# A change to a kernel

A Trainium2 kernel in Tile for eight cores. Each change is traced through the code before it is run; then its result is given, and at the end why.

## The inputs

From the reference program:

~~~python
kernel_name = 'mk_adj_resnorm_d2_adj_r2_12ec9a'
~~~

The reference program's inputs, by name, type and shape, before any split over the cores:

~~~text
x: bfloat16 [4096, 128]
adj: bfloat16 [4096, 4096]
L0_gnn_gcn_w: bfloat16 [128, 128]
L0_gnn_gcn_b: bfloat16 [128]
L0_gnn_ln_g: bfloat16 [128]
L0_gnn_ln_b: bfloat16 [128]
L0_gnn_w_in: bfloat16 [128, 512]
L0_gnn_conv_w: bfloat16 [256, 4]
L0_gnn_conv_b: bfloat16 [256]
L0_gnn_w_xp: bfloat16 [256, 40]
L0_gnn_w_dt: bfloat16 [8, 256]
L0_gnn_b_dt: bfloat16 [256]
L0_gnn_A_log: bfloat16 [256, 16]
L0_gnn_D_skip: bfloat16 [256]
L0_gnn_w_out: bfloat16 [256, 128]
L1_gnn_x2: bfloat16 [4096, 128]
L1_gnn_eps1: bfloat16 [1]
L1_gnn_eps2: bfloat16 [1]
L1_gnn_W1: bfloat16 [3, 128, 128]
L1_gnn_b1: bfloat16 [3, 128]
L1_gnn_W2: bfloat16 [3, 128, 128]
L1_gnn_b2: bfloat16 [3, 128]
L1_gnn_Wm: bfloat16 [128, 256]
L1_gnn_bm: bfloat16 [128]
~~~

## The kernel

This version passes the check below. Lines that stand in the diff are not repeated here, as marked.

~~~python
import numpy as np
from concourse import bass, mybir
dt = mybir.dt
BF, F32 = dt.bfloat16, dt.float32
ACT = mybir.ActivationFunctionType
OP = mybir.AluOpType
G = [list(range(8))]
# ... lines 8 to 13 stand in the diff
    ins = {n: t[tuple(slice(None) for _ in t.shape)] for n, t in ins.items()}
    V, S, P, T, Y = nc.vector, nc.scalar, nc.gpsimd, nc.tensor, nc.sync
    tabn = np.ones((8, 128, 1), np.float32)
    tabn[0] = 0.0
    table = nc.inline_tensor(tabn)
    with (
        tc.sbuf_pool(name="cst", bufs=1) as cst,
        tc.sbuf_pool(name="big", bufs=1) as big,
        tc.sbuf_pool(name="rot", bufs=2) as rot,
        tc.psum_pool(name="pw", bufs=3) as pw,
        tc.psum_pool(name="pe", bufs=2) as pe,
        tc.psum_pool(name="pb", bufs=2) as pb_,
        tc.psum_pool(name="py", bufs=1) as py_,
    ):
        def psw(shape=(128, 512), dtype=F32):
            return pw.tile(list(shape), dtype, tag="w", name="w")
        def rt_(shape, dtype, tag, bufs=2):
            return rot.tile(list(shape), dtype, tag=tag, name=tag, bufs=bufs)
        rcv = [big.tile([128, 8, 96], BF, name=f"rcv{k}") for k in range(NCH)]
        yr = [big.tile([128, 8, 32], BF, name=f"yr{k}") for k in range(NCH)]
        x1all = [big.tile([128, 8, 128], BF, name=f"x1all{k}") for k in range(NCH)]
        fin = [big.tile([128, 8, 256], BF, name=f"fin{i}") for i in range(2)]
        shared = [t[:] for t in rcv + yr + x1all + fin]
        with tc.collective(replica_groups=G, shared_outs=shared, sems=14) as cc:
            sem = list(cc.sems)
            def send(o, i, rearrange=None, repeat=None):
                s = sem.pop()
                inc = cc.remote_dma_broadcast_einops(o, i, remote_sem=s, rearrange=rearrange, repeat=repeat)
                cc.wait_inc(s, inc, acquire=[o])
            S.preload_act_table_set("natural_log_exp_and_others")
            ones = cst.tile([128, 128], BF, name="ones")
            V.memset(ones[:], 1.0)
            ident = cst.tile([128, 128], BF, name="ident")
            P.affine_select(out=ident[:], in_=ones[:], pattern=[[1, 128]], compare_op=OP.is_equal,
                            fill=0.0, base=0, channel_multiplier=-1)
            pid = Y.partition_id()
            pidg = P.partition_id()
            adjv = ins["adj"].rearrange("(k r) j -> k r j", k=NCH)
            adjr = [big.tile([128, 4096], BF, name=f"adjr{k}") for k in range(NCH)]
            adjh = big.tile([12, 4096], BF, name="adjh")
            x_sb = big.tile([128, 32, 128], BF, name="x_sb")
            x2_sb = big.tile([128, 32, 128], BF, name="x2_sb")
            Y.dma_start(out=adjr[0][:], in_=ins["adj"][bass.ds(pid * 128, 128), :])
            for k in range(NCH):
                Y.dma_start(out=adjh[3 * k:3 * k + 3, :], in_=ins["adj"][bass.ds((pid * 128 + (1024 * k + 4093) % 4096) % 4096, 3), :])
            xv = ins["x"].rearrange("(b p) d -> p b d", p=128)
            for i in range(2):
                Y.dma_start(out=x_sb[:, 16 * i:16 * i + 16, :], in_=xv[:, 16 * i:16 * i + 16, :])
            def ld(name, shape, src, eng, dtype=BF, **kw):
                t = cst.tile(list(shape), dtype, name=name)
                eng.dma_start(out=t[:], in_=src, **kw)
                return t
            row = lambda n: ins[n].rearrange("(o k) -> o k", o=1)
            col = lambda n: ins[n].rearrange("(p o) -> p o", o=1)
            pv = cst.tile([128, 16], BF, name="pv")
            gcn_w = ld("gcn_w", [128, 128], ins["L0_gnn_gcn_w"][:, :], S)
            w_in = ld("w_in", [128, 512], ins["L0_gnn_w_in"][:, :], S)
            P.dma_start(out=pv[:, 0:1], in_=col("L0_gnn_gcn_b"))
            P.dma_start(out=pv[:, 1:2], in_=col("L0_gnn_ln_g"))
            P.dma_start(out=pv[:, 2:3], in_=col("L0_gnn_ln_b"))
            convwb = ld("convwb", [128, 256, 4], ins["L0_gnn_conv_w"].partition_broadcast(128), P)
            w_xp = ld("w_xp", [128, 2, 40], ins["L0_gnn_w_xp"].rearrange("(h p) k -> p h k", p=128), P)
            w_dt = ld("w_dt", [8, 256], ins["L0_gnn_w_dt"][:, :], P)
            mk = ld("mk", [128, 1], table[bass.ds(pidg, 1), :, :].rearrange("o p k -> (o p) k"), P, dtype=F32)
            alog = ld("alog", [32, 16], ins["L0_gnn_A_log"].rearrange("(s c) n -> s c n", s=8)[bass.ds(pidg, 1), :, :].rearrange("o c n -> (o c) n"), P)
            convb = ld("convb", [1, 256], row("L0_gnn_conv_b"), P)
            brow = cst.tile([1, 288], BF, name="brow")
            V.memset(brow[:, 256:288], 0.0)
            P.dma_start(out=brow[:, 0:256], in_=row("L0_gnn_b_dt"))
            for k in range(1, NCH):
                Y.dma_start(out=adjr[k][:], in_=ins["adj"][bass.ds(pid * 128 + 1024 * k, 128), :])
            Dbc = ld("Dbc", [128, 256], ins["L0_gnn_D_skip"].partition_broadcast(128), Y)
            w_out = ld("w_out", [128, 2, 128], ins["L0_gnn_w_out"].rearrange("(h p) k -> p h k", p=128), Y)
            xown = ld("xown", [128, NCH, 128], ins["x"].rearrange("(k r) d -> k r d", k=NCH)[:, bass.ds(pid * 128, 128), :].rearrange("k p d -> p k d"), Y)
            bmb = ld("bmb", [128, 128], ins["L1_gnn_bm"].partition_broadcast(128), Y)
            W1 = ld("W1", [128, 3, 128], ins["L1_gnn_W1"].rearrange("l e d -> e l d"), Y)
            W2 = ld("W2", [128, 3, 128], ins["L1_gnn_W2"].rearrange("l e d -> e l d"), Y)
            Wm = ld("Wm", [128, 256], ins["L1_gnn_Wm"][:, :], Y)
            pv2 = cst.tile([128, 8], BF, name="pv2")
            for i in range(3):
                Y.dma_start(out=pv2[:, 2 + i:3 + i], in_=ins["L1_gnn_b1"][i, :].rearrange("(p o) -> p o", o=1))
                Y.dma_start(out=pv2[:, 5 + i:6 + i], in_=ins["L1_gnn_b2"][i, :].rearrange("(p o) -> p o", o=1))
            Y.dma_start(out=pv2[:, 0:1], in_=ins["L1_gnn_eps1"].partition_broadcast(128))
            Y.dma_start(out=pv2[:, 1:2], in_=ins["L1_gnn_eps2"].partition_broadcast(128))
            cen = cst.tile([128, 128], BF, name="cen")
            V.tensor_scalar(out=cen[:], in0=ident[:], scalar1=-1.0 / 128, scalar2=None, op0=OP.add)
            onesm = cst.tile([128, 128], BF, name="onesm")
            V.memset(onesm[:], 1.0 / 128)
            onef = cst.tile([128, 1], F32, name="onef")
            V.memset(onef[:], 1.0)
            epsb = cst.tile([128, 1], F32, name="epsb")
            V.memset(epsb[:], 1e-5)
            sel0 = cst.tile([128, 8], BF, name="sel0")
            sel = cst.tile([128, 8], BF, name="sel")
            P.affine_select(out=sel0[:], in_=ones[:, 0:8], pattern=[[-16, 8]], compare_op=OP.is_ge,
                            fill=0.0, base=0, channel_multiplier=1)
            P.affine_select(out=sel[:], in_=sel0[:], pattern=[[16, 8]], compare_op=OP.is_ge,
                            fill=0.0, base=15, channel_multiplier=-1)
            pvf = cst.tile([128, 3], F32, name="pvf")
            V.tensor_copy(out=pvf[:], in_=pv[:, 0:3])
            wc = cst.tile([128, 4, 256], BF, name="wc")
            for k in range(4):
                V.tensor_tensor(out=wc[:, k, :], in0=w_in[:, 0:256], in1=convwb[:, :, k], op=OP.mult)
            negA = cst.tile([32, 16], F32, name="negA")
            S.activation(out=negA[:], in_=alog[:], func=ACT.Exp)
            V.tensor_scalar(out=negA[:], in0=negA[:], scalar1=-1.0, scalar2=None, op0=OP.mult)
            selA = cst.tile([32, 4, 8, 16], BF, name="selA")
            P.affine_select(out=selA[:].rearrange("p g c n -> p (g c) n"), in_=negA[:].unsqueeze(1).to_broadcast([32, 32, 16]),
                            pattern=[[-1, 32], [0, 16]], compare_op=OP.is_equal, fill=0.0, base=0, channel_multiplier=1)
            selC = cst.tile([96, 8, 16], BF, name="selC")
            P.affine_select(out=selC[:], in_=ones[0:96, :].rearrange("p (c n) -> p c n", c=8), pattern=[[0, 8], [-1, 16]],
                            compare_op=OP.is_equal, fill=0.0, base=-80, channel_multiplier=1)
            W288 = cst.tile([128, 2, 288], BF, name="W288")
            wxT = cst.tile([8, 2, 128], BF, name="wxT")
            ps = psw([8, 2, 128], BF)
            for h in range(2):
                T.transpose(ps[:, h, :], w_xp[:, h, 0:8], ident[:])
            V.tensor_copy(out=wxT[:], in_=ps[:])
            ps = psw([128, 2, 256])
            for h in range(2):
                T.matmul(ps[:, h, :], lhsT=wxT[:, h, :], rhs=w_dt[:], start=True, stop=True)
            V.tensor_copy(out=W288[:, :, 0:256], in_=ps[:])
            V.tensor_copy(out=W288[:, :, 256:288], in_=w_xp[:, :, 8:40])
            adjT = big.tile([128, 32, NCH, 132], BF, name="adjT")
            uT = [big.tile([128, 256], BF, name=f"uT{k}") for k in range(NCH)]
            duT = [big.tile([128, 256], BF, name=f"duT{k}") for k in range(NCH)]
# ... lines 140 to 195 stand in the diff
                             stop=False, skip_group_check=True)
                for h in range(2):
                    for j in range(4):
# ... lines 199 to 381 stand in the diff
~~~

## The check

Each version is built for the chip and then run in the instruction-level simulator with its race detector on. The run must end, and the outputs must be finite and agree with the reference within bounds. A version can fail by a data race, a semaphore race, a deadlock, NaN or inf, wrong values, a read of memory that it has not written, or a refusal by the build. The simulator fills memory that was never written with NaN and refuses most reads of bytes that still belong to an earlier tile. Tile gives a tile its slot at its first write; tiles of one tag take their slots in the order in which the code first writes them, while other ready work may be reordered; a deadlock over slots is found when the kernel is built. The race detector takes semaphore waits and drains, with what follows from them, as order. Queue order serves between TensorE's matmuls and transposes, except in the row-tile case below; on another engine it does not order a compute instruction's write after an earlier compute instruction's read, whatever the distance. It also counts as data races, when nothing orders them, two engines on one PSUM bank and 32-partition quadrant, reads included; two matmuls from different row tiles of one tiling mode into one bank and quadrant; and two Pool instructions in which different Q7 cores both read or both write the same 16 partitions, the cores being counted from each operand's start partition. A wait on an engine's compute instruction covers its earlier compute instructions. Most reads of SBUF or PSUM bytes last written under another tensor's name are refused, padding included.

## Change 1, to the kernel above

~~~diff
--- before.py
+++ after.py
@@ -8,6 +8,85 @@
 NCH = 4
 def input_shard_spec():
     return {}
+class Plan:
+    def __init__(self, res, lat=0.17):
+        self.free = {"PE": 0.0, "ACT": 0.0, "DVE": 0.0, "POOL": 0.0}
+        self.tok = {}
+        self.res = {n: [0.0] * c for n, c in res.items()}
+        self.lat = lat
+        self.streams = []
+    def add(self, prio, gen, start=0.0):
+        st = {"p": prio, "g": gen, "t": start, "e": None}
+        st["n"] = next(gen, None)
+        if st["n"] is not None:
+            self.streams.append(st)
+    def est(self, st):
+        o = st["n"]
+        t = 0.0
+        for d in o.get("deps", ()):
+            if d not in self.tok:
+                return None
+            a, e = self.tok[d]
+            t = max(t, a, )
+        best = None
+        for r in o.get("acq", ()):
+            if not self.res[r]:
+                return None
+            t = max(t, self.res[r][0])
+        for i, (e, c) in enumerate(o["eng"]):
+            s = t
+            if o.get("chain", True):
+                s = max(s, st["t"] + (self.lat if st["e"] not in (None, e) else 0.0))
+            s = max(s, self.free[e])
+            f = s + c + o.get("pen", (0,) * 4)[i]
+            if best is None or f < best[0]:
+                best = (f, s, e, c)
+        return best
+    def run(self):
+        while self.streams:
+            cand = []
+            for st in self.streams:
+                b = self.est(st)
+                if b is not None:
+                    cand.append((b, st))
+            assert cand, [(st["n"], st["p"]) for st in self.streams]
+            s0 = min(b[1] for b, _ in cand)
+            e0 = next(b[2] for b, _ in cand if b[1] == s0)
+            b, st = min(((b, st) for b, st in cand if b[2] == e0 and b[1] <= s0 + 0.15),
+                        key=lambda x: (x[1]["p"], x[0][1]))
+            _, s, e, c = b
+            o = st["n"]
+            f = s + c
+            self.free[e] = f
+            st["t"], st["e"] = f, e
+            for r in o.get("acq", ()):
+                self.res[r].pop(0)
+            for r in o.get("rel", ()):
+                self.res[r].append(f + self.lat)
+                self.res[r].sort()
+            for t, extra in o.get("out", ()):
+                self.tok[t] = (f + self.lat + extra, e)
+            try:
+                st["n"] = st["g"].send(e)
+            except StopIteration:
+                self.streams.remove(st)
+def op(eng, cost=None, deps=(), out=(), acq=(), rel=(), chain=True, pen=None):
+    if isinstance(eng, str):
+        eng = [(eng, cost)]
+    if isinstance(out, str):
+        out = [(out, 0.0)]
+    one = lambda v: (v,) if isinstance(v, str) else tuple(v)
+    d = {"eng": eng, "deps": one(deps), "out": [(o, 0.0) if isinstance(o, str) else o for o in out],
+         "acq": one(acq), "rel": one(rel), "chain": chain}
+    if pen:
+        d["pen"] = pen
+    return d
+def mm(cols):
+    return max(0.03, cols * 0.00060)
+def ac(n, ptr=0, sb=0):
+    return 0.051 + n / 1200 + 0.042 * sb + 0.093 * ptr
+def dv(n, rate=1, ptr=0):
+    return (62 + n / rate) / 960 + 0.06 * ptr
 def kernel(tc, ins, outs):
     nc = tc.nc
     out = outs[0][:, :]
@@ -140,56 +219,86 @@
             szT = [big.tile([128, 256], BF, name=f"szT{k}") for k in range(NCH)]
             res = [big.tile([128, 128], F32, name=f"res{k}") for k in range(NCH)]
             hTs = [big.tile([128, 131], BF, name=f"hT{k}") for k in range(NCH)]
+            def both(o, i, e):
+                if e == "DVE":
+                    V.tensor_copy(out=o, in_=i)
+                else:
+                    S.activation(out=o, in_=i, func=ACT.Copy)
+            EV = lambda n: [("ACT", ac(n)), ("DVE", dv(n))]
             def transposes(k):
-                for g in range(4):
-                    ps = psw([128, 8, 128], BF)
-                    for j in range(8):
-                        b = g * 8 + j
-                        T.transpose(ps[:, j, :], adjr[k][:, b * 128:(b + 1) * 128], ident[:])
-                    dst = adjT[:, g * 8:(g + 1) * 8, k, 4:132]
-                    if k == 0 and g % 2 == 0:
-                        V.tensor_copy(out=dst, in_=ps[:])
-                    else:
-                        S.activation(out=dst, in_=ps[:], func=ACT.Copy)
+                ps = {}
+                def tp():
+                    for g in range(4):
+                        yield op("PE", mm(1024), deps=f"adj{k}", acq="w", out=f"tp{k}{g}", chain=False)
+                        ps[g] = psw([128, 8, 128], BF)
+                        for j in range(8):
+                            b = g * 8 + j
+                            T.transpose(ps[g][:, j, :], adjr[k][:, b * 128:(b + 1) * 128], ident[:])
+                def ev():
+                    for g in range(4):
+                        e = yield op(EV(1024), deps=f"tp{k}{g}", rel="w", out=f"adjT{k}{g}", chain=False, pen=(0, 0.0 if k == 0 else 1.5))
+                        both(adjT[:, g * 8:(g + 1) * 8, k, 4:132], ps[g][:], e)
+                return tp(), ev()
             def halos():
+                yield op("PE", 1.3, deps="halo", acq="w")
                 ps = psw([128, 32, 12], BF)
                 for b in range(32):
                     T.transpose(ps[:, b, :], adjh[:, b * 128:(b + 1) * 128], ident[0:12, 0:12])
+                yield op("DVE", dv(384), rel="w", out="halos")
                 V.tensor_copy(out=adjT[:, :, :, 1:4], in_=ps[:].rearrange("p b (k r) -> p b k r", k=NCH))
-            def silu(ps, o):
+            def silu(ps, o, deps=(), rel=(), out=()):
+                yield op("DVE", dv(256), deps=deps, rel=rel)
                 vc = rt_([128, 256], F32, "vc")
                 V.tensor_scalar(out=vc[:], in0=ps, scalar1=-40.0, scalar2=None, op0=OP.max)
+                yield op("ACT", 3 * ac(256, sb=1) + 0.2)
                 e = rt_([128, 256], F32, "ve")
                 S.activation(out=e[:], in_=vc[:], func=ACT.Exp, scale=-1.0)
                 S.activation(out=e[:], in_=e[:], func=ACT.Ln, bias=onef[:])
                 S.activation(out=e[:], in_=e[:], func=ACT.Exp, scale=-1.0)
+                yield op("DVE", dv(256), out=out)
                 V.tensor_tensor(out=o, in0=vc[:], in1=e[:], op=OP.mult)
             def front(k):
                 n = 131
+                yield op("PE", mm(16 * n), deps=["xa", f"adjT{k}0", f"adjT{k}1", "halos"], acq="w")
                 pa = psw()
-                for b in range(32):
-                    T.matmul(pa[:, 0:n], lhsT=x_sb[:, b, :], rhs=adjT[:, b, k, 1:132], start=(b == 0), stop=(b == 31))
+                for b in range(16):
+                    T.matmul(pa[:, 0:n], lhsT=x_sb[:, b, :], rhs=adjT[:, b, k, 1:132], start=(b == 0), stop=False)
+                yield op("PE", mm(16 * n), deps=["xb", f"adjT{k}2", f"adjT{k}3"])
+                for b in range(16, 32):
+                    T.matmul(pa[:, 0:n], lhsT=x_sb[:, b, :], rhs=adjT[:, b, k, 1:132], start=False, stop=(b == 31))
+                e = yield op(EV(n), rel="w", pen=(0.1, 0))
                 axs = rt_([128, 131], BF, "axs")
-                V.tensor_copy(out=axs[:], in_=pa[:, 0:n])
+                both(axs[:], pa[:, 0:n], e)
+                yield op("PE", mm(n), acq="w")
                 p2 = psw()
                 T.matmul(p2[:, 0:n], lhsT=gcn_w[:], rhs=axs[:], start=True, stop=True)
+                e = yield op([("ACT", ac(n, 1)), ("DVE", dv(n, 1, 1))], rel="w", pen=(0.1, 0))
                 hr = rt_([128, 131], BF, "hr")
-                V.tensor_scalar(out=hr[:], in0=p2[:, 0:n], scalar1=pvf[:, 0:1], scalar2=0.0, op0=OP.add, op1=OP.max)
+                if e == "DVE":
+                    V.tensor_scalar(out=hr[:], in0=p2[:, 0:n], scalar1=pvf[:, 0:1], scalar2=0.0, op0=OP.add, op1=OP.max)
+                else:
+                    S.activation(out=hr[:], in_=p2[:, 0:n], func=ACT.Relu, bias=pvf[:, 0:1])
+                yield op("PE", mm(n), acq="w")
                 p3 = psw()
                 T.matmul(p3[:, 0:n], lhsT=cen[:], rhs=hr[:], start=True, stop=True)
+                yield op("ACT", ac(n))
                 sq = rt_([128, 131], BF, "sq")
                 S.activation(out=sq[:], in_=p3[:, 0:n], func=ACT.Square)
+                yield op("PE", mm(n), acq="w")
                 p4 = psw()
                 T.matmul(p4[:, 0:n], lhsT=onesm[:], rhs=sq[:], start=True, stop=True)
+                yield op("ACT", 2 * ac(n, sb=1) + 0.1, rel="w")
                 rs = rt_([128, 131], F32, "rs")
                 S.activation(out=rs[:], in_=p4[:, 0:n], func=ACT.Ln, bias=epsb[:])
                 S.activation(out=rs[:], in_=rs[:], func=ACT.Exp, scale=-0.5)
+                yield op("DVE", dv(n, 1, 1) + dv(n, 4, 1) + (0.13 if k == 0 else 0), rel="w", out=f"hT{k}")
                 hn = rt_([128, 131], BF, "hn")
                 V.scalar_tensor_tensor(out=hn[:], in0=p3[:, 0:n], scalar=pvf[:, 1:2], in1=rs[:], op0=OP.mult, op1=OP.mult)
                 hT = hTs[k]
                 V.tensor_scalar(out=hT[:], in0=hn[:], scalar1=pvf[:, 2:3], scalar2=None, op0=OP.add)
                 if k == 0:
                     V.tensor_scalar(out=hT[:, 0:3], in0=hT[:, 0:3], scalar1=mk[:], scalar2=None, op0=OP.mult)
+                yield op("PE", mm(1300), acq="w")
                 px = psw([128, 2, 128])
                 for h in range(2):
                     T.matmul(px[:, h, :], lhsT=convb[:, h * 128:(h + 1) * 128], rhs=ones[0:1, :], start=(h == 0),
@@ -199,183 +308,288 @@
                         T.matmul(px[:, h, :], lhsT=wc[:, j, h * 128:(h + 1) * 128], rhs=hT[:, j:j + 128],
                                  start=False, stop=(j == 3), skip_group_check=True)
                 u = rt_([128, 2, 128], BF, "u")
-                silu(px[:].rearrange("p h t -> p (h t)"), u[:].rearrange("p h t -> p (h t)"))
+                yield from silu(px[:].rearrange("p h t -> p (h t)"), u[:].rearrange("p h t -> p (h t)"), rel="w")
+                yield op("PE", mm(900), acq="w")
                 pt = psw()
                 T.matmul(pt[:, 0:288], lhsT=ones[0:1, :], rhs=brow[:], start=True, stop=False)
                 for h in range(2):
                     T.matmul(pt[:, 0:288], lhsT=u[:, h, :], rhs=W288[:, h, :], start=False, stop=(h == 1))
+                snd = rt_([128, 8, 96], BF, "snd")
+                e = rt_([128, 256], F32, "se")
+                yield op("DVE", dv(256))
+                V.tensor_scalar(out=e[:], in0=pt[:, 0:256], scalar1=40.0, scalar2=None, op0=OP.min)
+                yield op("PE", mm(256), acq="w")
                 pu = psw([128, 2, 128], BF)
                 for h in range(2):
                     T.transpose(pu[:, h, :], u[:, h, :], ident[:])
-                snd = rt_([128, 8, 96], BF, "snd")
-                e = rt_([128, 256], F32, "se")
-                V.tensor_scalar(out=e[:], in0=pt[:, 0:256], scalar1=40.0, scalar2=None, op0=OP.min)
-                S.activation(out=uT[k][:], in_=pu[:].rearrange("p h t -> p (h t)"), func=ACT.Copy)
+                yield op("ACT", 2 * ac(256, sb=1) + 0.1)
                 S.activation(out=e[:], in_=e[:], func=ACT.Exp)
                 S.activation(out=e[:], in_=e[:], func=ACT.Ln, bias=onef[:])
+                yield op("ACT", ac(256), rel="w", out=f"uT{k}")
+                S.activation(out=uT[k][:], in_=pu[:].rearrange("p h t -> p (h t)"), func=ACT.Copy)
+                yield op("DVE", dv(256), chain=False)
                 V.tensor_copy(out=snd[:, :, 64:96], in_=pt[:, 256:288].unsqueeze(1).to_broadcast([128, 8, 32]))
                 r8 = lambda ap: ap.rearrange("p (s c) -> p s c", s=8)
+                yield op("DVE", dv(256) + dv(256, 2), deps=f"uT{k}", rel="w")
                 V.tensor_tensor(out=snd[:, :, 0:32], in0=r8(pt[:, 0:256]), in1=r8(e[:]), op=OP.max)
                 V.tensor_tensor(out=snd[:, :, 32:64], in0=snd[:, :, 0:32], in1=r8(uT[k][:]), op=OP.mult)
+                yield op("POOL", 0.06, out=[(f"rcv{k}", 1.6)])
                 send(rcv[k][:], snd[:], rearrange="R p S f -> S p R f")
             def zbranch(k):
+                yield op("PE", mm(256), deps=f"hT{k}", acq="w")
                 pz = psw()
                 T.matmul(pz[:, 0:256], lhsT=hTs[k][:, 3:131], rhs=w_in[:, 256:512], start=True, stop=True)
-                silu(pz[:, 0:256], szT[k][:])
+                yield from silu(pz[:, 0:256], szT[k][:], rel="w")
+                yield op([("DVE", dv(256, 2)), ("POOL", 0.55)], deps=f"uT{k}", out=f"z{k}", pen=(0.5, 0))
                 V.tensor_tensor(out=duT[k][:], in0=uT[k][:], in1=Dbc[:], op=OP.mult)
             hl = [None] * 4
             pyt = py_.tile([128, 2, 8, 32], F32, name="pyt")
-            pc = [0]
+            NU = 8
             def scan(k):
+                rT, Cr, dA, pbt, hst, hct = {}, {}, {}, {}, {}, {}
+                ys = rt_([128, 8, 32], BF, "ys")
                 py = pyt[:, k % 2, :, :]
-                ys = rt_([128, 8, 32], BF, "ys")
-                for q in range(2):
-                    rs = slice(4 * q, 4 * q + 4)
-                    pr = psw([96, 4, 128], BF)
-                    for r in range(4):
-                        T.transpose(pr[:, r, :], rcv[k][:, 4 * q + r, :], ident[:])
-                    rT = rt_([96, 512], BF, "rT")
-                    S.activation(out=rT[:], in_=pr[:].rearrange("p r t -> p (r t)"), func=ACT.Copy)
-                    pC = pe.tile([128, 512], F32, tag="e", name="e")
-                    T.matmul(pC[:], lhsT=selC[64:96].rearrange("p c n -> p (c n)"), rhs=rT[64:96, :], start=True, stop=True)
-                    Cr = rt_([128, 4, 128], BF, "Cr")
-                    S.activation(out=Cr[:].rearrange("p r t -> p (r t)"), in_=pC[:], func=ACT.Copy)
-                    for g in range(4):
-                        pd = pe.tile([128, 512], F32, tag="e", name="e")
-                        T.matmul(pd[:], lhsT=selA[:, g, :, :].rearrange("p c n -> p (c n)"), rhs=rT[0:32, :], start=True, stop=True)
-                        dA = rt_([128, 512], F32, "dA", 4)
-                        S.activation(out=dA[:], in_=pd[:], func=ACT.Exp)
-                        bT = rt_([128, 4, 8, 16], BF, "bT", 4)
-                        P.tensor_tensor(out=bT[:], in0=rcv[k][:, rs, 32 + 8 * g:40 + 8 * g].unsqueeze(3).to_broadcast([128, 4, 8, 16]),
-                                        in1=rcv[k][:, rs, 64:80].unsqueeze(2).to_broadcast([128, 4, 8, 16]), op=OP.mult)
-                        pb = pb_.tile([128, 4, 128], F32, tag="b", name="b")
+                def prep():
+                    for q in range(2):
+                        yield op("PE", mm(512), deps=f"rcv{k}", acq=["w", "rT"])
+                        pr = psw([96, 4, 128], BF)
                         for r in range(4):
-                            T.matmul(pb[:, r, :], lhsT=bT[:, r, :, :].rearrange("p c n -> p (c n)"), rhs=ident[:], start=True, stop=True)
-                        hs = rt_([128, 4, 128], BF, "hs", 4)
-                        V.tensor_tensor_scan(out=hs[:].rearrange("p r t -> p (r t)"), data0=dA[:],
-                                             data1=pb[:].rearrange("p r t -> p (r t)"),
-                                             initial=(0.0 if hl[g] is None else hl[g][:]), op0=OP.mult, op1=OP.add)
-                        if not (k == NCH - 1 and q == 1):
-                            hl[g] = rt_([128, 1], F32, f"hl{g}")
-                            S.activation(out=hl[g][:], in_=hs[:, 3, 127:128], func=ACT.Copy)
-                        hc = rt_([128, 4, 128], BF, "hc", 4)
-                        pc[0] += 1
-                        eng = P if pc[0] % 2 and not (k == NCH - 1 and q == 1) else V
-                        eng.tensor_tensor(out=hc[:], in0=hs[:], in1=Cr[:], op=OP.mult)
-                        for r in range(4):
-                            T.matmul(py[:, 4 * q + r, 8 * g:8 * g + 8], lhsT=hc[:, r, :], rhs=sel[:], start=True, stop=True)
-                    S.activation(out=ys[:, rs, :], in_=py[:, rs, :], func=ACT.Copy)
-                send(yr[k][:], ys[:], rearrange="R p S f -> S p R f")
-            def lnorm(s, o, k):
+                            T.transpose(pr[:, r, :], rcv[k][:, 4 * q + r, :], ident[:])
+                        e = yield op(EV(512), rel="w", pen=(0, 0.4))
+                        rT[q] = rt_([96, 512], BF, "rT")
+                        both(rT[q][:], pr[:].rearrange("p r t -> p (r t)"), e)
+                        for g in range(4):
+                            if g == 1:
+                                yield op("PE", mm(512), acq="e")
+                                pC = pe.tile([128, 512], F32, tag="e", name="e")
+                                T.matmul(pC[:], lhsT=selC[64:96].rearrange("p c n -> p (c n)"), rhs=rT[q][64:96, :], start=True, stop=True)
+                                e = yield op(EV(512), acq="Cr", rel="e", out=f"Cr{k}{q}", pen=(0, 0.4))
+                                Cr[q] = rt_([128, 4, 128], BF, "Cr")
+                                both(Cr[q][:].rearrange("p r t -> p (r t)"), pC[:], e)
+                            yield op("PE", mm(512), acq="e", rel=("rT" if g == 3 else ()))
+                            pd = pe.tile([128, 512], F32, tag="e", name="e")
+                            T.matmul(pd[:], lhsT=selA[:, g, :, :].rearrange("p c n -> p (c n)"), rhs=rT[q][0:32, :], start=True, stop=True)
+                            yield op("ACT", ac(512), acq="dA", rel="e", out=f"dA{k}{q}{g}")
+                            dA[q, g] = rt_([128, 512], F32, "dA", 5)
+                            S.activation(out=dA[q, g][:], in_=pd[:], func=ACT.Exp)
+                def bprod():
+                    for q in range(2):
+                        rs = slice(4 * q, 4 * q + 4)
+                        for g in range(4):
+                            e = yield op([("POOL", 1.0), ("DVE", 0.6)], deps=f"rcv{k}", acq="bT", out=f"bT{k}{q}{g}", chain=False, pen=(0, 1.0))
+                            bT = rt_([128, 4, 8, 16], BF, "bT", 5)
+                            (P if e == "POOL" else V).tensor_tensor(
+                                out=bT[:], in0=rcv[k][:, rs, 32 + 8 * g:40 + 8 * g].unsqueeze(3).to_broadcast([128, 4, 8, 16]),
+                                in1=rcv[k][:, rs, 64:80].unsqueeze(2).to_broadcast([128, 4, 8, 16]), op=OP.mult)
+                            pbt[q, g, 0] = bT
+                def bmm():
+                    for q in range(2):
+                        for g in range(4):
+                            yield op("PE", mm(512), deps=f"bT{k}{q}{g}", acq="b", rel="bT", out=f"pb{k}{q}{g}", chain=False)
+                            pb = pb_.tile([128, 4, 128], F32, tag="b", name="b")
+                            for r in range(4):
+                                T.matmul(pb[:, r, :], lhsT=pbt[q, g, 0][:, r, :, :].rearrange("p c n -> p (c n)"), rhs=ident[:],
+                                         start=True, stop=True)
+                            pbt[q, g] = pb
+                def scans():
+                    for q in range(2):
+                        for g in range(4):
+                            yield op("DVE", 1.15, deps=[f"dA{k}{q}{g}", f"pb{k}{q}{g}"] + ([f"hl{g}{2 * k + q - 1}"] if 2 * k + q else []),
+                                     acq="hs", rel=["b", "dA"], out=f"hs{k}{q}{g}", chain=False)
+                            hs = rt_([128, 4, 128], BF, "hs", 5)
+                            hst[q, g] = hs
+                            V.tensor_tensor_scan(out=hs[:].rearrange("p r t -> p (r t)"), data0=dA[q, g][:],
+                                                 data1=pbt[q, g][:].rearrange("p r t -> p (r t)"),
+                                                 initial=(0.0 if hl[g] is None else hl[g][:]), op0=OP.mult, op1=OP.add)
+                def hls():
+                    for q in range(2):
+                        for g in range(4):
+                            if not (k == NCH - 1 and q == 1):
+                                yield op("ACT", 0.1, deps=f"hs{k}{q}{g}", out=f"hl{g}{2 * k + q}", chain=False)
+                                hl[g] = rt_([128, 1], F32, f"hl{g}")
+                                S.activation(out=hl[g][:], in_=hst[q, g][:, 3, 127:128], func=ACT.Copy)
+                def outs_():
+                    for q in range(2):
+                        rs = slice(4 * q, 4 * q + 4)
+                        for g in range(4):
+                            last = k == NCH - 1 and q == 1
+                            e = yield op([("POOL", 1.11), ("DVE", 0.335)], deps=[f"hs{k}{q}{g}", f"Cr{k}{q}"], acq="hc",
+                                         rel=["hs"] + (["Cr"] if g == 3 else []), pen=(0, 0.0 if last else 1.5), chain=False)
+                            hc = rt_([128, 4, 128], BF, "hc", 5)
+                            (P if e == "POOL" else V).tensor_tensor(out=hc[:], in0=hst[q, g][:], in1=Cr[q][:], op=OP.mult)
+                            yield op("PE", 0.12, rel="hc")
+                            for r in range(4):
+                                T.matmul(py[:, 4 * q + r, 8 * g:8 * g + 8], lhsT=hc[:, r, :], rhs=sel[:], start=True, stop=True)
+                        e = yield op(EV(128))
+                        both(ys[:, rs, :], py[:, rs, :], e)
+                    yield op("POOL", 0.06, out=[(f"yr{k}", 1.4)])
+                    send(yr[k][:], ys[:], rearrange="R p S f -> S p R f")
+                return prep(), bprod(), bmm(), scans(), hls(), outs_()
+            def lnorm(s, o):
+                yield op("DVE", 0.45)
                 st = rt_([128, 6], F32, "st")
                 mv = rt_([128, 2], F32, "mv")
                 rt = rt_([128, 1], F32, "rt")
                 V.bn_stats(out=st[:], in_=s)
                 V.bn_aggr(out=mv[:], in_=st[:])
+                yield op("ACT", 0.4)
                 S.activation(out=rt[:], in_=mv[:, 1:2], func=ACT.Ln, bias=epsb[:])
                 S.activation(out=rt[:], in_=rt[:], func=ACT.Exp, scale=-0.5)
+                yield op("DVE", dv(128, 2, 2))
                 V.tensor_scalar(out=o, in0=s, scalar1=mv[:, 0:1], scalar2=rt[:], op0=OP.subtract, op1=OP.mult)
                 return mv, rt
             def gate(k):
+                yield op("DVE", 2 * dv(256, 2), deps=[f"yr{k}", f"z{k}"])
                 yg = rt_([128, 256], BF, "yg")
                 V.tensor_tensor(out=yg[:], in0=yr[k][:].rearrange("p s c -> p (s c)"), in1=duT[k][:], op=OP.add)
                 V.tensor_tensor(out=yg[:], in0=yg[:], in1=szT[k][:], op=OP.mult)
+                yield op("PE", mm(256), acq="w")
                 pg = psw([128, 2, 128], BF)
                 for h in range(2):
                     T.transpose(pg[:, h, :], yg[:, h * 128:(h + 1) * 128], ident[:])
+                e = yield op(EV(256), rel="w")
                 ygd = rt_([128, 2, 128], BF, "ygd")
-                V.tensor_copy(out=ygd[:], in_=pg[:])
+                both(ygd[:], pg[:], e)
+                yield op("PE", mm(256), acq="w")
                 po = psw()
                 for h in range(2):
                     T.matmul(po[:, 0:128], lhsT=ygd[:, h, :], rhs=w_out[:, h, :], start=(h == 0), stop=(h == 1))
+                yield op("DVE", dv(128), rel="w")
                 s1 = rt_([128, 128], F32, "s1")
                 V.tensor_tensor(out=s1[:], in0=po[:, 0:128], in1=xown[:, k, :], op=OP.add)
                 x1 = rt_([128, 128], BF, "x1")
-                mv, rt = lnorm(s1[:], x1[:], k)
+                mv, rt = yield from lnorm(s1[:], x1[:])
+                yield op("POOL", 0.06, out=[(f"x1{k}", 2.0)])
                 send(x1all[k][:], x1[:], repeat="R p f -> S p R f")
+                yield op("POOL", 0.7, out=f"res{k}")
                 P.tensor_scalar(out=res[k][:], in0=s1[:], scalar1=mv[:, 0:1], scalar2=rt[:], op0=OP.subtract, op1=OP.mult)
                 P.tensor_tensor(out=res[k][:], in0=res[k][:], in1=bmb[:], op=OP.add)
             WT = cst.tile([128, 8, 128], BF, name="WT")
             pvf2 = cst.tile([128, 8], F32, name="pvf2")
             def weights():
+                yield op("DVE", 0.3)
                 V.tensor_copy(out=pvf2[:], in_=pv2[:])
+                e2 = cst.tile([128, 2], F32, name="e2")
+                V.tensor_scalar(out=e2[:], in0=pvf2[:, 0:2], scalar1=2.0, scalar2=None, op0=OP.add)
                 for m, W in enumerate((W1, W2)):
-                    e2 = cst.tile([128, 1], F32, name=f"e2{m}")
-                    V.tensor_scalar(out=e2[:], in0=pvf2[:, m:m + 1], scalar1=2.0, scalar2=None, op0=OP.add)
+                    yield op("PE", mm(384), acq="w")
                     ps = psw([128, 3, 128], BF)
                     for l in range(3):
                         T.transpose(ps[:, l, :], W[:, l, :], ident[:])
-                    S.activation(out=WT[:, m * 3, :], in_=ps[:, 0, :], func=ACT.Copy, scale=e2[:])
+                    yield op("ACT", ac(384) + 0.2, rel="w")
+                    S.activation(out=WT[:, m * 3, :], in_=ps[:, 0, :], func=ACT.Copy, scale=e2[:, m:m + 1])
                     S.activation(out=WT[:, m * 3 + 1:m * 3 + 3, :], in_=ps[:, 1:3, :], func=ACT.Copy)
+                yield op("PE", mm(256), acq="w")
                 ps = psw([128, 2, 128], BF)
                 for m in range(2):
                     T.transpose(ps[:, m, :], Wm[:, m * 128:(m + 1) * 128], ident[:])
+                yield op("ACT", ac(256), rel="w", out="WT")
                 S.activation(out=WT[:, 6:8, :], in_=ps[:], func=ACT.Copy)
             def axmm(pa, xs, j0, j1, b0):
                 for b in range(j0, j1):
                     T.matmul(pa[:].rearrange("p (k t) -> p k t", k=NCH), lhsT=xs[:, b - b0, :], rhs=adjT[:, b, :, 4:132],
                              start=(b == 0), stop=(b == 31))
+            o = {}
             def mlp(m, pa):
-                cur = [rt_([128, 256], BF, f"ml{q}") for q in range(2)]
-                V.tensor_copy(out=cur[0][:], in_=pa[:, 0:256])
-                S.activation(out=cur[1][:], in_=pa[:, 256:512], func=ACT.Copy)
-                for l in range(3):
-                    for q in range(2):
-                        nxt = rt_([128, 256], BF, f"ml{q}") if l < 2 or m == 0 else big.tile([128, 256], BF, name=f"o2{q}")
+                def half(q):
+                    eng = ("DVE", "ACT")[q]
+                    sl = slice(256 * q, 256 * q + 256)
+                    c = (dv(256, 1, 1), ac(256, 1))[q]
+                    yield op(eng, c, deps=f"ax{m}", rel="w" if q else ())
+                    cur = rt_([128, 256], BF, f"ml{q}")
+                    both(cur[:], pa[0][:, sl], eng)
+                    for l in range(3):
+                        yield op("PE", mm(256), deps="WT", acq="w")
+                        nxt = rt_([128, 256], BF, f"ml{q}") if l < 2 else big.tile([128, 256], BF, name=f"o{m}{q}")
                         pm = psw()
-                        T.matmul(pm[:, 0:256], lhsT=WT[:, m * 3 + l, :], rhs=cur[q][:], start=True, stop=True)
+                        T.matmul(pm[:, 0:256], lhsT=WT[:, m * 3 + l, :], rhs=cur[:], start=True, stop=True)
+                        yield op(eng, c, rel="w", out=f"o{m}{q}{l}")
                         b = pvf2[:, 2 + 3 * m + l:3 + 3 * m + l]
                         if q == 0:
                             V.tensor_scalar(out=nxt[:], in0=pm[:, 0:256], scalar1=b, scalar2=0.0, op0=OP.add, op1=OP.max)
                         else:
                             S.activation(out=nxt[:], in_=pm[:, 0:256], func=ACT.Relu, bias=b)
-                        cur[q] = nxt
-                return cur
-            transposes(0)
-            halos()
-            front(0)
-            with tc.issue_after(cc.last_trigger.ins):
-                P.dma_start(out=x2_sb[:], in_=ins["L1_gnn_x2"].rearrange("(b p) d -> p b d", p=128))
-            transposes(1)
-            front(1)
-            transposes(2)
-            front(2)
-            scan(0)
-            transposes(3)
-            front(3)
-            zbranch(0)
-            zbranch(1)
-            scan(1)
-            gate(0)
-            zbranch(2)
-            weights()
-            scan(2)
-            gate(1)
-            zbranch(3)
-            pa2 = psw()
-            axmm(pa2, x2_sb, 0, 32, 0)
-            o2 = mlp(1, pa2)
-            scan(3)
-            pa1 = psw()
-            axmm(pa1, x1all[0], 0, 8, 0)
-            axmm(pa1, x1all[1], 8, 16, 8)
-            gate(2)
-            axmm(pa1, x1all[2], 16, 24, 16)
-            gate(3)
-            axmm(pa1, x1all[3], 24, 32, 24)
-            o1 = mlp(0, pa1)
+                        cur = nxt
+                    o[m, q] = cur
+                return half(0), half(1)
+            pax = {0: [None], 1: [None]}
+            def ax2():
+                for i in range(8):
+                    yield op("PE", mm(2048), deps=["x2"] + [f"adjT{k}{g}" for k in range(NCH) for g in range(4)], acq="w" if i == 0 else (), out="ax1" if i == 7 else ())
+                    if i == 0:
+                        pax[1][0] = psw()
+                    axmm(pax[1][0], x2_sb, 4 * i, 4 * i + 4, 0)
+            def ax1():
+                for k in range(NCH):
+                    for i in range(2):
+                        yield op("PE", mm(2048), deps=[f"x1{k}", "o122", "o112"][:1] + ["o102", "o112"], acq="w" if k == 0 and i == 0 else (),
+                                 out="ax0" if k == NCH - 1 and i == 1 else ())
+                        if k == 0 and i == 0:
+                            pax[0][0] = psw()
+                        axmm(pax[0][0], x1all[k], 8 * k + 4 * i, 8 * k + 4 * i + 4, 8 * k)
             outv = out.rearrange("(k r p) d -> p r k d", k=NCH, p=128)
-            for q in range(2):
+            def fina(q):
+                yield op("PE", mm(256), deps=[f"o1{q}2", f"o0{q}2"], acq="w")
                 pm = psw([128, 2, 128])
                 for a in range(2):
-                    cs = slice(a * 128, (a + 1) * 128)
-                    T.matmul(pm[:, a, :], lhsT=o2[q][:, cs], rhs=WT[:, 7, :], start=True, stop=False)
-                    T.matmul(pm[:, a, :], lhsT=o1[q][:, cs], rhs=WT[:, 6, :], start=False, stop=True)
+                    T.matmul(pm[:, a, :], lhsT=o[1, q][:, a * 128:(a + 1) * 128], rhs=WT[:, 7, :], start=(a == 0), stop=False,
+                             skip_group_check=True)
+                yield op("PE", mm(256), deps=[f"o0{q}2"])
+                for a in range(2):
+                    T.matmul(pm[:, a, :], lhsT=o[0, q][:, a * 128:(a + 1) * 128], rhs=WT[:, 6, :], start=False, stop=True,
+                             skip_group_check=True)
                 xo = rt_([128, 2, 128], BF, "xo")
+                s2 = rt_([128, 2, 128], F32, "s2")
+                st = rt_([128, 2, 6], F32, "st2")
+                mv = rt_([128, 2, 2], F32, "mv2")
+                rt = rt_([128, 2, 1], F32, "rt2")
+                yield op("DVE", 0.9 + 2 * dv(128), deps=[f"res{2 * q}", f"res{2 * q + 1}"], rel="w")
                 for a in range(2):
-                    s2 = rt_([128, 128], F32, "s2", 4)
-                    V.tensor_tensor(out=s2[:], in0=pm[:, a, :], in1=res[2 * q + a][:], op=OP.add)
-                    lnorm(s2[:], xo[:, a, :], 2 * q + a)
+                    V.tensor_tensor(out=s2[:, a, :], in0=pm[:, a, :], in1=res[2 * q + a][:], op=OP.add)
+                    V.bn_stats(out=st[:, a, :], in_=s2[:, a, :])
+                    V.bn_aggr(out=mv[:, a, :], in_=st[:, a, :])
+                yield op("ACT", 0.4)
+                S.activation(out=rt[:], in_=mv[:, :, 1:2], func=ACT.Ln, bias=epsb[:])
+                S.activation(out=rt[:], in_=rt[:], func=ACT.Exp, scale=-0.5)
+                yield op("DVE", 2 * dv(128, 2, 2))
+                for a in range(2):
+                    V.tensor_scalar(out=xo[:, a, :], in0=s2[:, a, :], scalar1=mv[:, a, 0:1], scalar2=rt[:, a, :],
+                                    op0=OP.subtract, op1=OP.mult)
+                yield op("POOL", 0.06)
                 send(fin[q][:], xo[:].rearrange("p a d -> p (a d)"), repeat="R p f -> S p R f")
                 for a in range(2):
                     Y.dma_start(out=outv[:, :, 2 * q + a, :], in_=fin[q][:, :, a * 128:(a + 1) * 128])
+            def x2load():
+                yield op("POOL", 0.55, deps="rcv0s", out=[("x2", 9.0)])
+                P.dma_start(out=x2_sb[:], in_=ins["L1_gnn_x2"].rearrange("(b p) d -> p b d", p=128))
+            plan = Plan({"w": 3, "e": 2, "b": 2, "dA": 5, "bT": 5, "hs": 5, "hc": 5, "rT": 2, "Cr": 2})
+            for e in plan.free:
+                plan.free[e] = 16.5
+            for n, t in (("adj0", 16.6), ("halo", 16.9), ("xa", 19.8), ("xb", 22.6), ("adj1", 25.8), ("adj2", 29.0), ("adj3", 32.2)):
+                plan.tok[n] = (t, "SP")
+            def addall(p, gens):
+                for g in gens:
+                    plan.add(p, g)
+            plan.add(-1, halos())
+            addall(0, transposes(0))
+            plan.add(1, front(0))
+            plan.tok["rcv0s"] = (35.5, "POOL")
+            plan.add(2, x2load())
+            for k in range(1, NCH):
+                addall(10 * k - 4, transposes(k))
+                plan.add(10 * k - 5, front(k))
+            for k in range(NCH):
+                for i, g in enumerate(scan(k)):
+                    plan.add(10 * k + 7 + 0.1 * (3, 2, 1, 4, 0, 5)[i], g)
+                plan.add(10 * k + 9, zbranch(k))
+                plan.add(10 * k + 14 if k < 3 else 0, gate(k))
+            plan.add(30, weights(), 50.0)
+            plan.add(31, ax2(), 50.0)
+            addall(32, mlp(1, pax[1]))
+            plan.add(33, ax1())
+            addall(34, mlp(0, pax[0]))
+            for q in range(2):
+                plan.add(35, fina(q))
+            ET = mybir.EngineType
+            with tc.manual_schedule(engines={ET.PE, ET.Activation, ET.DVE, ET.Pool}):
+                plan.run()
~~~

### Trace

1. Hunks in order.
 - Hunk 1 adds `Plan`, `op`, `mm`, `ac`, `dv`: Python that runs at build time, no buffers.
 - Hunk 2 turns `transposes`, `halos`, `silu` and `front` into generators. It touches tag `w` (3 banks), `adjT`, `hTs` and the rotating tags `vc`, `ve`, `axs`, `hr`, `sq`, `rs`, `hn`.
 - Hunk 3 does the same for the rest of `front`, `zbranch`, `scan`, `lnorm`, `gate`, `weights`, `mlp`, the calls of `axmm` and the final part. `dA`, `bT`, `hs`, `hc` go to 5 buffers. `e2` becomes `[128, 2]`, `s2`, `mv2`, `rt2` become two-row tiles, and the final matmul uses `start=(a == 0)`. Emission runs under `tc.manual_schedule`.

2. Does code run at the right moment? `add` calls `next(gen)`, which stops at the first `yield op`. `run` picks a stream, books tokens and slots, and then `st["g"].send(e)` emits the code after that yield. So an instruction is emitted only when its `deps` are in `self.tok`, hence after its producer was emitted. `silu` and `lnorm` are reached by `yield from`, and `lnorm` returns `mv, rt`. `op` with `out=()` or `deps=()` normalises to an empty list or tuple. The helper code is sound Python.

3. Do tokens cover every data read?
 - Front, k=0: the first half waits on `xa`, `adjT00`, `adjT01`, `halos`; the second on `xb`, `adjT02`, `adjT03`. Columns 1:132 are read; 1:4 come from `halos`, 4:132 from `ev`. Column 0 is never read.
 - `zbranch`: `hT{k}`, then `uT{k}` for `duT`; `gate` waits on `z{k}` and `yr{k}`.
 - `ax1` slices its list to `x1{k}` and adds `o102`, `o112`, which are `mlp(1)` at l=2, q=0 and 1.
 - `fina(q)` waits on `o1{q}2`, `o0{q}2` and both `res`.
 - `duT` stays on `V` even if the plan says POOL; only a time estimate is wrong.

4. The scan state. Index 2k+q runs 0 to 7. At 0, `hl[g]` is None and `initial` is 0.0. At index 3 (k=1, q=1) the scan waits on `hl{g}2`, emitted by `hls` for k=1, q=0, so the Python cell holds the right tile. At 7 the guard `not (k == NCH - 1 and q == 1)` skips the copy. `hl{g}` has two slots: a new one is written after the scan that read the old one was emitted.

5. Does `hs` return too early? The plan frees it at the `hc` product, yet `hst[q, g][:, 3, 127:128]` is read by ACT too. If the product came first, a later scan could be emitted before that copy, and DVE would stall on the copy. The ACT copy needs only the finished scan, and `hls` has the best priority of its scan (7.0 against 7.5), so ACT reaches it without needing the stalled DVE op unless some ACT op ahead does. Tile still holds the slot until both readers are done, so bytes are safe; what is at stake is a stall, or a deadlock in the fixed engine order.

6. Slot counts on `w`. Front takes and frees: `pa`, `p2`, then `p3` and `p4` together (freed by Exp and by the `hT` step), `px`, then `pt` and `pu` (freed at `uT` and at the last DVE step). These balance. `rT` is freed at g=3, after the `selC` read at g=1; `Cr` at g=3 of `outs_`. `bT` is freed at `bmm`, `b` and `dA` at the scan. All match the last reader.

7. One imbalance: in `mlp`, `rel="w" if q else ()` frees `pa` at half 1 on ACT while half 0 on DVE may still be to come. Under `mlp(1)`, DVE is loaded with `scan(2)` at priority 27.4 against 32. Then a fourth `w` tile may be emitted early, and PE would wait for a slot. It stalls only if both other slots are held as well, and those are short-lived with readers mostly on ACT. A cycle further needs DVE work ahead of half 0 that depends on PE work behind the stall. Possible, not shown.

8. Tags the plan does not count, two slots each. `vc` is written and last read on DVE, so a third write emitted before the first mult would lock DVE. Holders are `front` and `zbranch`. For k=0 both open near hT0, while DVE is light. Later, zbranch(1) at 19 beats front(3) at 25, then zbranch(2) at 29, zbranch(3) at 39; of ops ready together, a mult of a stream with the better priority goes before a `vc` write of one with a worse priority. Three at once needs two streams still on ACT together with a DVE gap. No trace can exclude it by hand, but the ordering likely works against it. `mv` and `rt` of `gate` live until the Pool op; gates are spaced by scans.

9. Can the plan itself lock? `assert cand` would then fire. Later scans could take `b` or `dA` from earlier ones. `bprod(0)` outranks `bprod(1)` on the same `bT` slots, so `bmm` order follows k. For `dA`, selection by earliest start and then priority gives the slot to k=0 whenever both wait. No full capture appears.

10. PSUM. The final tile: a=0 with `start` clears the bits of the bank over its quadrants, as the Trainium skill's PSUM page says; a=1 without start then finds clear bits and overwrites; the later pair accumulates. Columns are disjoint. `pyt` holds single matmuls with start and stop, so cleared bits hurt nobody. Its halves share a bank with ACT or DVE reads, and Tile's same-bank tracking within one tensor orders them. Would `outs_(2)` overwrite `py` half 0 before `outs_(0)` reads it? `scans(2)` waits for all of `scans(1)`, and `outs_(0)` outranks it, so the order holds.

11. Operands. `both` gives only ACT or DVE for PSUM; Pool gets `hs`, `Cr`, `rcv`, all SBUF from partition 0. `rt[:, a, :]` and `e2[:, m:m + 1]` are F32 `[128, 1]`. `Relu` with a bias pointer is an ordinary ACTIVATE. `rt` and `mv` of `fina` are written before their reads.

12. Semaphores and space. Sends: 4 + 4 + 4 + 2 = 14, equal to `sems=14`; every core builds the same order. The extra buffers add about 5 KiB of `rot` plus 1 KiB of `big`; the large tiles sum near 125 KiB, constants and `rot` near 60 KiB, well under 208. `x2_sb` is loaded before `ax2` through token `x2`, and Tile adds the DMA wait.

13. Weighing: nothing certain was found. The leading risk is a slot deadlock in the fixed engine order, through `pa` in `mlp` (step 7) or `vc` (step 8). The riskiest new access is the early return of `pa`, closed for bytes by Tile's release on all accessors. The forecast is a pass, with deadlock as the main alternative.

Verdict before the run: it passes the check (chance of passing: 69 in 100).

### Result

The version passed the check.

## Why change 1 passed

A near version read memory that it had not written, or went out of bounds:

~~~text
concourse.bass_interp.WorkerFailure: Worker process crashed during simulation: 1 (exit code 1), 2 (exit code 1), 3 (exit code 1), 4 (exit code 1), 5 (exit code 1), 6 (exit code 1), 8 (exit code 1)
Worker 1 raised RuntimeError: Attempt to read data for sbuf tensor adjT_242 (id: 60) accessed memory that's partially uninitialized
(The other workers' errors are in this exception's `raised`, and on stderr.)
~~~

From that version to this one:

~~~diff
--- before.py
+++ after.py
@@ -237,5 +237,5 @@
                 def ev():
                     for g in range(4):
-                        e = yield op(EV(1024), deps=f"tp{k}{g}", rel="w", out=f"adjT{k}", chain=False, pen=(0, 0.0 if k == 0 else 1.5))
+                        e = yield op(EV(1024), deps=f"tp{k}{g}", rel="w", out=f"adjT{k}{g}", chain=False, pen=(0, 0.0 if k == 0 else 1.5))
                         both(adjT[:, g * 8:(g + 1) * 8, k, 4:132], ps[g][:], e)
                 return tp(), ev()
@@ -260,9 +260,9 @@
             def front(k):
                 n = 131
-                yield op("PE", mm(16 * n), deps=["xa", f"adjT{k}", "halos"], acq="w")
+                yield op("PE", mm(16 * n), deps=["xa", f"adjT{k}0", f"adjT{k}1", "halos"], acq="w")
                 pa = psw()
                 for b in range(16):
                     T.matmul(pa[:, 0:n], lhsT=x_sb[:, b, :], rhs=adjT[:, b, k, 1:132], start=(b == 0), stop=False)
-                yield op("PE", mm(16 * n), deps="xb")
+                yield op("PE", mm(16 * n), deps=["xb", f"adjT{k}2", f"adjT{k}3"])
                 for b in range(16, 32):
                     T.matmul(pa[:, 0:n], lhsT=x_sb[:, b, :], rhs=adjT[:, b, k, 1:132], start=False, stop=(b == 31))
@@ -516,5 +516,5 @@
             def ax2():
                 for i in range(8):
-                    yield op("PE", mm(2048), deps=["x2"] + [f"adjT{k}" for k in range(NCH)], acq="w" if i == 0 else (), out="ax1" if i == 7 else ())
+                    yield op("PE", mm(2048), deps=["x2"] + [f"adjT{k}{g}" for k in range(NCH) for g in range(4)], acq="w" if i == 0 else (), out="ax1" if i == 7 else ())
                     if i == 0:
                         pax[1][0] = psw()
~~~

The fragile place is the handoff through `adjT`. Emission order is the order in which Tile sees reads and writes: a matmul emitted before a block's copy is a read before any write, and no later write can be waited for. For a token, `est` holds an op back only on `if d not in self.tok`; the stored time only moves the estimated start. So the first setting of a name satisfies it.

Here `ev` sets `out=f"adjT{k}{g}"`, one name for each group of 8 blocks. `front` asks for `adjT{k}0` and `adjT{k}1` before blocks 0 to 15, and for `adjT{k}2` and `adjT{k}3` before 16 to 31. `ax2` lists all 16 names.

The near version set `out=f"adjT{k}"` in all four trips, so the name existed after g=0, with only blocks 0 to 7 copied. The first half of `front` reads up to block 15, and its second half waited for `xb` alone. The message, "sbuf tensor adjT_242 ... partially uninitialized", fits; it names no reader or k. Of the two readers that wait on this name, `front` is the likely one, through either half. `ax2` had the same gap, but it starts at 50.0 or later and probably ran after the copies.

The rule that an unwritten read is refused is the simulator's, shown by the message. A chip result is not run.

The trace in hindsight. Step 3 decided it: it lists the per-group names that `front` waits on. It does not list the 16 names of `ax2`, nor say that a shared name would pass after one group.

Step 10, "waits for all of `scans(1)`", is false. `scans(2)` at q=0 waits for `hl{g}3` of its own g, so its g=0 scan may be emitted before `scans(1)` has reached g=1 to 3 of q=1. No token orders `outs_(0)` before `outs_(2)`, so that closing rested on priorities, a guess. Step 12's "near 60 KiB" is low: the printed tiles of constants and `rot` sum to about 70 KiB, so the total is near 194 KiB, which still fits in 208 but is not well under it.

The pass settles that the doubts of steps 5, 7 and 8 (`hs`, `pa`, `vc`) gave no deadlock in this schedule, and that the `pyt` reuse gave no wrong result. Other cost figures could give another order; none was run.

To carry over. Where a change emits instructions from a planner at build time, check that each token a reader waits on is set once, by the last write that it stands for, and that the tokens together cover every write that reader needs. A name set in every loop trip is satisfied by the first.
